# A change to a kernel

A Trainium2 kernel in raw Bass. Each change is traced through the code before it is run; then its result is given, and at the end why.

## The inputs

From the reference program:

~~~python
kernel_name = 'mk_xattn_seq_d4_seqx_r8_687a22'
~~~

The reference program's inputs, by name, type and shape:

~~~text
x: float32 [4, 256, 256]
ctx_2048: float32 [4, 64, 256]
mask_BxS2_ik0: int32 [4, 64]
mask_BxS2_bf1: bool [4, 64]
L0_xattn_q_w: float32 [256, 256]
L0_xattn_q_b: float32 [256]
L0_xattn_kv_w: float32 [256, 512]
L0_xattn_kv_b: float32 [512]
L0_xattn_out_w: float32 [256, 256]
L0_xattn_out_b: float32 [256]
L0_xattn_postnorm_w: float32 [256]
L0_xattn_mlp_w1: float32 [256, 1024]
L0_xattn_mlp_b1: float32 [1024]
L0_xattn_mlp_w2: float32 [1024, 256]
L0_xattn_mlp_b2: float32 [256]
L1_xattn_ln1_scale: float32 [256]
L1_xattn_ln1_offset: float32 [256]
L1_xattn_wq1: float32 [256, 2048]
L1_xattn_bq1: float32 [2048]
L1_xattn_wk1: float32 [256, 2048]
L1_xattn_bk1: float32 [2048]
L1_xattn_wv1: float32 [256, 2048]
L1_xattn_bv1: float32 [2048]
L1_xattn_wo1: float32 [2048, 256]
L1_xattn_bo1: float32 [256]
L1_xattn_bias_k1: float32 [1, 1, 16, 128]
L1_xattn_bias_v1: float32 [1, 1, 16, 128]
L1_xattn_ln2_scale: float32 [256]
L1_xattn_ln2_offset: float32 [256]
L1_xattn_wq2: float32 [256, 2048]
L1_xattn_bq2: float32 [2048]
L1_xattn_wk2: float32 [256, 2048]
L1_xattn_bk2: float32 [2048]
L1_xattn_wv2: float32 [256, 2048]
L1_xattn_bv2: float32 [2048]
L1_xattn_wo2: float32 [2048, 256]
L1_xattn_bo2: float32 [256]
L1_xattn_bias_k2: float32 [1, 1, 16, 128]
L1_xattn_bias_v2: float32 [1, 1, 16, 128]
L1_xattn_ln_mlp_scale: float32 [256]
L1_xattn_ln_mlp_offset: float32 [256]
L1_xattn_w_fc1: float32 [256, 1024]
L1_xattn_b_fc1: float32 [1024]
L1_xattn_w_fc2: float32 [1024, 256]
L1_xattn_b_fc2: float32 [256]
L2_xattn_ln1_w: float32 [256]
L2_xattn_ln1_b: float32 [256]
L2_xattn_q_w: float32 [256, 256]
L2_xattn_q_b: float32 [256]
L2_xattn_k_w: float32 [256, 256]
L2_xattn_k_b: float32 [256]
L2_xattn_v_w: float32 [256, 256]
L2_xattn_v_b: float32 [256]
L2_xattn_cproj_w: float32 [256, 256]
L2_xattn_cproj_b: float32 [256]
L2_xattn_ln2_w: float32 [256]
L2_xattn_ln2_b: float32 [256]
L2_xattn_fc_w: float32 [256, 1024]
L2_xattn_fc_b: float32 [1024]
L2_xattn_proj_w: float32 [1024, 256]
L2_xattn_proj_b: float32 [256]
L3_xattn_ln1_scale: float32 [256]
L3_xattn_ln1_offset: float32 [256]
L3_xattn_wq1: float32 [256, 2048]
L3_xattn_bq1: float32 [2048]
L3_xattn_wk1: float32 [256, 2048]
L3_xattn_bk1: float32 [2048]
L3_xattn_wv1: float32 [256, 2048]
L3_xattn_bv1: float32 [2048]
L3_xattn_wo1: float32 [2048, 256]
L3_xattn_bo1: float32 [256]
L3_xattn_bias_k1: float32 [1, 1, 16, 128]
L3_xattn_bias_v1: float32 [1, 1, 16, 128]
L3_xattn_ln2_scale: float32 [256]
L3_xattn_ln2_offset: float32 [256]
L3_xattn_wq2: float32 [256, 2048]
L3_xattn_bq2: float32 [2048]
L3_xattn_wk2: float32 [256, 2048]
L3_xattn_bk2: float32 [2048]
L3_xattn_wv2: float32 [256, 2048]
L3_xattn_bv2: float32 [2048]
L3_xattn_wo2: float32 [2048, 256]
L3_xattn_bo2: float32 [256]
L3_xattn_bias_k2: float32 [1, 1, 16, 128]
L3_xattn_bias_v2: float32 [1, 1, 16, 128]
L3_xattn_ln_mlp_scale: float32 [256]
L3_xattn_ln_mlp_offset: float32 [256]
L3_xattn_w_fc1: float32 [256, 1024]
L3_xattn_b_fc1: float32 [1024]
L3_xattn_w_fc2: float32 [1024, 256]
L3_xattn_b_fc2: float32 [256]
~~~

## The kernel

This version passes the check below. Parts that the changes do not touch are left out, as marked.

~~~python
import numpy as np
from contextlib import ExitStack
import concourse.bass as bass
from concourse import mybir
F32 = mybir.dt.float32
F32R = mybir.dt.float32r
I32 = mybir.dt.int32
U8 = mybir.dt.uint8
ACT = mybir.ActivationFunctionType
ALU = mybir.AluOpType
AX = mybir.AxisListType
P = 128
D = 256
DH = D // P
B = 4
S = 256
C = 64
TOK = B * S
TILES = TOK // P
H = 16
PAIRS = H // 2
HD = 16
HK = 128
F = 1024
FT = F // P
KEYS0 = S + C
VO = HD + 1
MASKED = -1.0e30
WIDTH = 4 * D
RING = 3
ATTN = [("L1", 1), ("L1", 2), ("L3", 1), ("L3", 2)]
COLS = {}
def _col(name, n):
    COLS[name] = (sum(w for _, w in COLS.values()), n)
# ... lines 35 to 60 left out
NCOLS = sum(w for _, w in COLS.values())
ROWS = ["L0_out_b", "L0_mlp_b2", "L1_b_fc2", "L2_cproj_b", "L2_proj_b", "L3_b_fc2"]
UPDATES = [("L0", TILES), ("M0", B), ("T0", TILES), ("T1", TILES), ("M1", B),
           ("L2", TILES), ("M2", B), ("T2", TILES), ("T3", TILES), ("M3", B)]
def rows_before(phase):
    n = 0
    for name, k in UPDATES:
        if name == phase:
            return n
        n += k
    return n
def norms_before(phase):
    n = 0
    for name, k in UPDATES[1:]:
        if name == phase:
            return n
        n += k
    return n
def build(nc, t):
    ctx = ExitStack()
    with ctx:
        def sb(name, shape, dt=F32):
            return ctx.enter_context(nc.sbuf_tensor(name, shape, dt))
        def sem(name):
            return ctx.enter_context(nc.semaphore(name))
# ... lines 86 to 99 left out
        arena = sb("arena", [P, 16384])
        A = arena[:, 0:8192].rearrange("p (d g r s k) -> p d g r s k", d=DH, g=2, r=PAIRS, s=4)
        VW = arena[:, 8192:16384].rearrange("p (b r n) -> p b r n", b=B, r=PAIRS)
# ... lines 103 to 106 left out
        vw0 = arena[:, 9728:10240].rearrange("p (d n) -> p d n", d=DH)
        ow0 = arena[:, 10240:10752].rearrange("p (d n) -> p d n", d=DH)
        copies_f = arena[:, 10752:11264].rearrange("p (w c n) -> p w c n", w=2, c=2)
        x0 = arena[:, 11264:13312].rearrange("p (t n) -> p t n", t=TILES)
        VC0 = arena[:, 13312:14336].rearrange("p (b r c) -> p b r c", b=B, r=PAIRS)
        prob0 = arena[:, 14336:14336 + 3 * 2 * KEYS0].rearrange("p (k n) -> p k n", k=3)
        HL = sb("HL", [P, DH, 2, KEYS0 + S], F32R)
        copies = sb("copies", [P, 2, 2, P], F32R)
        KQ = sb("KQ", [P, 3, 2, KEYS0], F32R)
        kq_full = sb("kq_full", [P, 2, KEYS0])
        KC = arena[:, 5632:9728].rearrange("p (m b n) -> p m b n", m=4, b=B)
        VC = sb("VC", [P, B, PAIRS, 2, VO])
        ctxD = sb("ctxD", [P, DH, B, 2 * C])
        Ab = sb("Ab", [P, DH, 2, H])
        cb = sb("cb", [2, 2, PAIRS, 4, C], F32R)
        cbb = sb("cbb", [2, 2, H], F32R)
        cb_round = sb("cb_round", [2, B * C + 1], F32R)
        VWb = sb("VWb", [VO, 2, D])
        bvz = sb("bvz", [P, H, VO])
        bo = sb("bo", [1, 4, D])
        ring = sb("ring", [P, RING, WIDTH])
        wp2 = ring[:, 0:2, :]
        vw2 = ring[:, 2, :].rearrange("p (w d n) -> p w d n", w=2, d=DH)
        w1 = sb("w1", [P, DH, F])
        w2 = sb("w2", [P, FT, D])
        KT = sb("KT", [P, 2, B * C + 1])
        split_a = HL[:, :, :, :].rearrange("p m c n -> p (m c n)")
        VT = split_a[:, 0:4 * B * C].rearrange("p (k c n) -> p k c n", k=2, c=2)
        wo = split_a[:, 4 * B * C:4 * B * C + 4 * D].rearrange("p (k c n) -> p k c n", k=2, c=2)
        bvs = KQ[:, :, :, :].rearrange("p k w n -> p (k w n)")[:, 0:2 * H * VO].rearrange("p (c n) -> p c n", c=2)
        z = sb("z", [P, 2, 2, D])
        hT = sb("hT", [P, 2, DH, 2 * P])
        stat = sb("stat", [P, 2, 2, 6])
        mv = sb("mv", [P, 2, 2, 2])
        var = sb("var", [P, 2, 2])
        rstd = sb("rstd", [P, 2, 2])
        neg_half = sb("neg_half", [P, 2])
        sq = sb("sq", [P, D])
        PN = H * C + H + 1
# ... lines 146 to 156 left out
        ps = ctx.enter_context(nc.psum_tensor("ps", [P, 8, 512], F32))
# ... lines 158 to 184 left out
        kq_ready = sem("kq_ready")
        pv0_ps = sem("pv0_ps")
        o0_ready = sem("o0_ready")
        rinv0_ready = sem("rinv0_ready")
        w0_pool = sem("w0_pool")
        t0_ps = sem("t0_ps")
        pt0_ready = sem("pt0_ready")
        kv_ps = sem("kv_ps")
        k_ready = sem("k_ready")
        kb_ready = sem("kb_ready")
        v_ready = sem("v_ready")
        v_rest = sem("v_rest")
        wo_ready = sem("wo_ready")
        wo_rest = sem("wo_rest")
        bv_ready = sem("bv_ready")
        bv_rest = sem("bv_rest")
        a_ps = sem("a_ps")
        a_ready = sem("a_ready")
        vw_ps = sem("vw_ps")
        vw_act = sem("vw_act")
        vw_dve = sem("vw_dve")
        head_used = sem("head_used")
        vwb_ps = sem("vwb_ps")
# ... lines 208 to 235 left out
        zmT_ps = sem("zmT_ps")
        hm_ready = sem("hm_ready")
        f1_ps = sem("f1_ps")
        hid_ready = sem("hid_ready")
        f2_ps = sem("f2_ps")
        dve_step = sem("dve_step")
        def col(name, i=0, n=1):
            at = COLS[name][0] + i
            return cols[:, at:at + n]
        HALF = H // 2 * C
        def jobs():
            out = []
            for b in range(B):
                out.append(("vc", 0, b, 0))
                for g in (2 * b, 2 * b + 1):
                    out.append(("v0", 0, g, 0))
            for m in range(4):
                out.append(("kc", 1, m, 0))
            for b in range(B):
                out.append(("vc", 1, b, 0))
            return out
        JOBS = jobs()
        NJ = len(JOBS)
        NJ0 = NJ - 8
        def job_bank(n):
            return 4 + n if n < 3 else 7 if n < NJ0 else (n - NJ0) % 7
        def act_jobs(n):
            return (n + 1) // 2
        BASE_BANK = (7, 7, 4, 5)
        OUT0 = 2 * PAIRS + 4
        block = ctx.enter_context(nc.Block())
        MLPS = {"M0": ("L0", 0), "M1": ("L1", 1), "M2": ("L2", 2), "M3": ("L3", 3)}
        @block.sync
        def _(sp):
# ... lines 270 to 283 left out
            def load_mlp(l):
                if l > 0:
                    sp.wait_ge(rows_done, rows_before(f"M{l - 1}") + B)
                sp.dma_start(w1[:, :, :], t["w1"][l]).then_inc(in_mlp, 16)
                sp.dma_start(w2[:, :, :], t["w2"][l]).then_inc(in_mlp, 16)
            def load_keys(a):
                if a > 0:
                    sp.wait_ge(vwb_ps, 2 * a - 1)
                sp.dma_start(bvz[:, :, :], t["bvz"][a]).then_inc(in_bv, 16)
                for h in range(H):
                    n = a * H + h
                    if n >= RING:
                        sp.wait_ge(head_used, n - RING + 1)
                    sp.dma_start(ring[:, n % RING, :], t["heads"][a, h]).then_inc(in_ring[n % RING], 16)
            load_mlp(0)
            load_keys(0)
# ... lines 300 to 314 left out
        def _(pool):
# ... lines 316 to 325 left out
            g.memset(prob[:, :, PN - 1:PN], 1.0).then_inc(pool_set, 1)
            pool.wait_ge(pool_set, 10)
            g.affine_select(out=ident[:, :], in_=ident[:, :], compare_op=ALU.not_equal, fill=1.0,
                            base=0, pattern=[[-1, P]], channel_multiplier=1).then_inc(pool_set, 1)
# ... lines 330 to 334 left out
            g.affine_select(out=perm[:, H:VO], in_=perm[:, H:VO], compare_op=ALU.not_equal, fill=1.0,
                            base=-H, pattern=[[-1, 1]], channel_multiplier=1).then_inc(pool_set, 1)
            g.memset(e16[:, HD:VO], 1.0).then_inc(pool_set, 1)
            g.memset(e16q[:, :].rearrange("p (q r) -> p q r", q=4)[:, :, HD:HD + 1], 1.0).then_inc(pool_set, 1)
            g.memset(e48[:, :].rearrange("p (q r) -> p q r", q=2)[:, :, 48:49], 1.0).then_inc(pool_set, 1)
            pool.wait_ge(pool_set, 17)
            g.memset(VC[0:C, :, :, 0, HD:VO], 1.0).then_inc(pool_set, 1)
            pool.wait_ge(pool_set, 18)
            g.memset(VC[C:P, :, :, 1, HD:VO], 1.0).then_inc(pool_set, 1)
            pool.wait_ge(pool_set, 19)
            g.memset(neg_half[:, :], -0.5).then_inc(consts_ready, 1)
            pool.wait_ge(consts_ready, 1)
            def add_row(dst, n, name):
                g.tensor_tensor(dst[:, n, :], x[:, n, :], brow[:, ROWS.index(name), :], ALU.add).then_inc(xb_ready, 1)
            pool.wait_ge(in_vec, 80)
            def keys(a, heads):
                for h in heads:
                    n = a * H + h
                    if n >= 2:
                        pool.wait_ge(a_ps, n - 1)
                    else:
                        pool.wait_ge(in_vec, 80)
                    l, i = ATTN[a]
                    g.tensor_copy(KT[:, n % 2, B * C:B * C + 1], col(f"{l}_bias_k{i}", h)).then_inc(kb_ready, 1)
                    if h == 0:
                        pool.wait_ge(bv_ready, a + 1)
                        g.tensor_tensor(bvs[:, 1, :], bvz[:, :, :].rearrange("p h c -> p (h c)"),
                                        bvs[:, 0, :].bitcast(F32), ALU.subtract).then_inc(bv_rest, 1)
                    pool.wait_ge(wo_ready, n + 1)
                    g.tensor_tensor(wo[:, n % 2, 1, :], ring[:, n % RING, 768:1024], wo[:, n % 2, 0, :].bitcast(F32),
                                    ALU.subtract).then_inc(wo_rest, 1)
            pool.wait_ge(in_w0, 16 * 4)
            for n in range(TILES * PAIRS):
                pool.wait_ge(rinv0_ready, n + 1)
                w = prob0[:, n % 3, :].rearrange("p (e c) -> p e c", e=2)
                g.tensor_tensor(w, w, rinv[:, n % 2, 0:2].unsqueeze(2).broadcast_to([P, 2, KEYS0]), ALU.mult)\
                    .then_inc(w0_pool, 1)
                if n < TILES:
                    add_row(x0, n, "L0_out_b")
            def power(phase, i, width):
                n, k = norms_before(phase) + i, i % 2
                pool.wait_ge(var_ready, n + 1)
                g.tensor_tensor(rstd[:, k, 0:width], var[:, k, 0:width], neg_half[:, 0:width], ALU.pow)\
                    .then_inc(rstd_ready, 1)
            def first_norms(a):
                power(f"T{a}", 0, 1)
                power(f"T{a}", 1, 1)
            def tokens(a):
                for n in range(TILES):
                    k = n % 2
                    if n + 2 < TILES:
                        power(f"T{a}", n + 2, 1)
                    pool.wait_ge(rinv_ready, 8 * a + n + 1)
                    pm = prob[:, k, 0:H // 2 * C].rearrange("p (h c) -> p h c", c=C)
                    g.tensor_tensor(pm, pm, rinv[:, k, 0:H // 2].unsqueeze(2).broadcast_to([P, H // 2, C]), ALU.mult)
                    pb = prob[:, k, H * C:H * C + H]
                    g.tensor_tensor(pb, pb, rinv[:, k, :], ALU.mult).then_inc(p_ready, 1)
            def mlp_rows(l, name):
                power(f"M{l}", 0, 2)
                power(f"M{l}", 1, 2)
                for b in range(B):
                    if 1 <= b < B - 1:
                        power(f"M{l}", b + 1, 2)
                    for n in (2 * b, 2 * b + 1):
                        if l > 0:
                            pool.wait_ge(zm_ready, l * B + b + 1)
                        add_row(x, n, name)
                    if l == 1 and b == 0:
                        pool.wait_ge(rows_done, rows_before("M1"))
                        g.memset(arena[:, 5632:9728], 0.0).then_inc(kc_clear, 1)
            pool.wait_ge(xb_ready, TILES)
            mlp_rows(0, "L0_mlp_b2")
            keys(0, range(2))
# ... lines 408 to 417 left out
            for n in range(TILES):
                if n + 2 < TILES:
                    power("L2", n + 2, 1)
                pool.wait_ge(z_ready, 2 * TILES + n + 1)
                add_row(x, n, "L2_cproj_b")
            mlp_rows(2, "L2_proj_b")
# ... lines 424 to 433 left out
        def _(pe):
            mm = nc.tensor.matmul
            def project(lo, hi):
                for n in range(lo, hi):
# ... lines 438 to 441 left out
                    if kind == "kc":
                        for d in range(DH):
                            mm(o[:, 0:B * C], wp2[:, d, 512 + i * P:512 + (i + 1) * P], ctxT[:, 0, d, :],
                               start=(d == 0), stop=False)
                        mm(o[:, 0:B * C], e16q[:, :], mask[0:1, l, :], start=False, stop=True).then_inc(proj_ps, 1)
                    elif kind == "vc":
                        w = vw0 if l == 0 else vw2[:, 0, :, :]
# ... lines 449 to 456 left out
            def attend0():
                N = TILES * PAIRS
                def pair_of(n):
                    return n // 2, n // 2 // PAIRS, (n // 2) % PAIRS, n % 2
                def base(t):
                    bank = BASE_BANK[t] if t < 4 else 7
                    b, m, w = t // 4, t // 2 % 2, t % 2
                    width = S if w else KEYS0
                    for d in range(DH):
                        last = mm(ps[:, bank, 0:width], w0[:, w, d, m * P:(m + 1) * P], kinT[:, d, b, KEYS0 - width:KEYS0],
                                  start=(d == 0), stop=(d == 1))
                    last.then_inc(base_ps, 1)
# ... lines 469 to 498 left out
                def turn(n):
                    pe.wait_ge(w0_pool, n + 1)
                    if n == 0:
                        pe.wait_ge(base_copied, 4)
                    if n >= 1:
                        pe.wait_ge(pt0_ready, n)
                    for c in range(5):
                        last = nc.tensor.transpose(ps[:, 4 + c // 4, (c % 4) * P:(c % 4 + 1) * P],
                                                   prob0[:, n % 3, c * P:(c + 1) * P], ident[:, :])
                    last.then_inc(t0_ps, 1)
# ... lines 509 to 525 left out
                def output(g):
                    if g == 0:
                        pe.wait_ge(in_w0, 16 * 4)
                    pe.wait_ge(o0_ready, PAIRS * (g // 2 + 1))
                    for d in range(DH):
                        last = mm(ps[:, 7, 256:512], oT0[:, g // 2 % 2, g % 2, d, :], ow0[:, d, :],
                                  start=(d == 0), stop=(d == 1))
                    last.then_inc(o_ps, 1)
                def bank7_read(i):
                    step, b = i % (2 * PAIRS), (i - OUT0) // (2 * PAIRS)
                    if i >= OUT0 and step in (4, 5):
                        pe.wait_ge(rows_done, 2 * b + step - 4 + 1)
                    elif 8 <= step < 12 and i // (2 * PAIRS) + 1 < B:
                        pe.wait_ge(base_copied, 4 * (i // (2 * PAIRS) + 1) + step - 8 + 1)
                    elif 12 <= step < 15 and i // (2 * PAIRS) + 1 < B:
                        n = 3 * (i // (2 * PAIRS) + 1) + step - 12
                        pe.wait_ge(proj_act if n % 2 == 0 else proj_dve, n // 2 + 1)
                    else:
                        pe.wait_ge(kq_ready, i + 5)
# ... lines 545 to 589 left out
                    pe.wait_ge(rows_done, g)
                    output(g)
            def heads_kv(a, h):
                n = a * H + h
                k, w = n % 2, ring[:, n % RING, :]
                pe.wait_ge(in_ring[n % RING], 16 * (n // RING + 1))
                if h >= 2:
                    pe.wait_ge(k_ready, n - 1)
                    pe.wait_ge(v_ready, n - 1)
                    pe.wait_ge(v_rest, n - 1)
                for d in range(DH):
                    mm(ps[:, k, 0:B * C], w[:, d * P:(d + 1) * P], ctxT[:, 0, d, :], start=(d == 0), stop=(d == 1))
                for d in range(DH):
                    last = mm(ps[:, k, 256:512], w[:, 256 + d * P:256 + (d + 1) * P], ctxT[:, h % 2, d, :],
                              start=(d == 0), stop=(d == 1))
                last.then_inc(kv_ps, 1)
            def turn_z(tile, n, bank=7):
                k = tile % 2
                pe.wait_ge(z_ready, n + 1)
                if n >= 1:
                    pe.wait_ge(h_ready, n)
                for d in range(DH):
                    last = nc.tensor.transpose(ps[:, bank, d * P:(d + 1) * P], z[:, k, 0, d * P:(d + 1) * P], ident[:, :])
                last.then_inc(zT_ps, 1)
            def keys(a, seq):
                l, i = ATTN[a]
                def products(h):
                    n = a * H + h
                    k, w = n % 2, ring[:, n % RING, :]
                    pe.wait_ge(k_ready, n + 1)
                    pe.wait_ge(kb_ready, n + 1)
                    if n >= 1:
                        pe.wait_ge(a_ready, n)
                    for d in range(DH):
                        mm(ps[:, 2 + d, 0:B * C + 1], w[:, 512 + d * P:512 + (d + 1) * P], KT[:, k, :], start=True, stop=True)
                    mm(ps[0:2, 4, 0:B * C + 1], col(f"{l}_bq{i}", 2 * h, 2), KT[:, k, :], start=True, stop=True).then_inc(a_ps, 1)
                    pe.wait_ge(v_rest, n + 1)
                    pe.wait_ge(wo_rest, n + 1)
                    if h == 0:
                        pe.wait_ge(rows_done, rows_before(f"T{a}"))
                    if n >= 2:
                        pe.wait_ge(vw_act, n - 1)
                        pe.wait_ge(vw_dve, n - 1)
                    for g in range(2):
                        for p, (c, e) in enumerate(((0, 0), (0, 1), (1, 0))):
                            last = mm(ps[:, 5 + k, g * D:(g + 1) * D], VT[:, k, c, g * P:(g + 1) * P], wo[:, k, e, :],
                                      start=(p == 0), stop=(p == 2))
                    last.then_inc(vw_ps, 1)
                    if h == 0:
                        pe.wait_ge(bv_rest, a + 1)
                    for p, (c, e) in enumerate(((0, 0), (0, 1), (1, 0))):
                        last = mm(ps[0:VO, 7, 0:D], bvs[:, c, h * VO:(h + 1) * VO], wo[:, k, e, :],
                                  start=(h == 0 and p == 0), stop=False)
                    last.then_inc(head_used, 1)
                for h in range(H):
                    if h >= 1 and h + 1 < H:
                        heads_kv(a, h + 1)
                    if h == 1:
                        pe.wait_ge(h_ready, seq * TILES + 1)
                    products(h)
                    if h == 0:
                        turn_z(0, seq * TILES, bank=6)
                mm(ps[0:VO, 7, 0:D], e16[:, :], bo[:, a, :], start=False, stop=True).then_inc(vwb_ps, 1)
            def tokens(a, seq):
                base = seq * TILES
                pe.wait_ge(a_ready, H * (a + 1))
                pe.wait_ge(ones_ready, 1)
                def odd_bias_rows():
                    pe.wait_ge(vwb_ready, 2 * a + 1)
                    pe.wait_ge(vw_act, H * (a + 1))
                    pe.wait_ge(vw_dve, H * (a + 1))
                    mm(ps[0:VO, 6, 0:D], perm[:, :], VWb[:, 0, :], start=True, stop=True).then_inc(vwb_ps, 1)
                def scores(g):
                    n, k, b = base + g, g % 2, g // 2
# ... lines 664 to 680 left out
                    for d in range(DH):
                        mm(ps[:, 2, 0:H], hT[:, k, d, 0:P], Ab[:, d, b % 2, :], start=(d == 0), stop=False)
                    mm(ps[:, 2, 0:H], ones_r[:, :], cbb[:, b % 2, :], start=False, stop=True).then_inc(s_ps, 1)
                def turn_p(g):
                    n, k = base + g, g % 2
                    pe.wait_ge(p_ready, 8 * a + g + 1)
                    pe.wait_ge(p_half, 8 * a + g + 1)
                    if n >= 1:
                        pe.wait_ge(pT_act, n)
                    if 8 * a + g >= 1:
                        pe.wait_ge(pT_dve, 8 * a + g)
                    for c in range(PAIRS):
                        nc.tensor.transpose(ps[:, 3 + c // 4, (c % 4) * P:(c % 4 + 1) * P],
                                            prob[:, k, c * P:(c + 1) * P], ident[:, :])
                    nc.tensor.transpose(ps[0:VO, 5, 0:P], prob[:, k, H * C:PN], ident[:, :]).then_inc(pT_ps, 1)
                def output(g):
                    n, k, b = base + g, g % 2, g // 2
                    pe.wait_ge(pT_act, n + 1)
                    pe.wait_ge(pT_dve, 8 * a + g + 1)
                    if g == 0:
                        pe.wait_ge(vwb_ready, 2 * a + 2)
                    if g >= 1:
                        pe.wait_ge(rows_done, rows_before(f"T{a}") + g)
                    for c in range(PAIRS):
                        mm(ps[:, 6, 0:D], pT[:, k, c, :], VW[:, b, c, :], start=(c == 0), stop=False)
                    mm(ps[:, 6, 0:D], pT[0:VO, k, 8, :], VWb[:, b % 2, :], start=False, stop=True).then_inc(o_ps, 1)
                for i in range(TILES + 1):
                    if i < TILES:
# ... lines 709 to 728 left out
                def queries(g):
                    pe.wait_ge(h_ready, base + g + 1)
                    if g >= 1:
                        pe.wait_ge(q_ready, g)
                    for m in range(4):
                        for d in range(DH):
                            last = mm(ps[:, 4, m * P:(m + 1) * P], wp2[:, d, m * P:(m + 1) * P], hT[:, g % 2, d, 0:P],
                                      start=(d == 0), stop=(d == 1))
                    last.then_inc(q_ps, 1)
                def scores(g):
                    k, b = g % 2, g // 2
                    pe.wait_ge(q_ready, g + 1)
                    for m in range(4):
                        last = mm(ps[:, m, 0:4 * C], qT2[:, k, m, :], KC[:, m, b, :], start=True, stop=True)
                    last.then_inc(s_ps, 1)
                def turn_p(g):
                    n, k = base + g, g % 2
                    pe.wait_ge(e_ready, n + 1)
                    pe.wait_ge(pT_act, n)
                    for c in range(PAIRS):
                        last = nc.tensor.transpose(ps[:, 5 + c // 4, (c % 4) * P:(c % 4 + 1) * P],
                                                   prob[:, k, c * P:(c + 1) * P], ident[:, :])
                    last.then_inc(pT_ps, 1)
                def values(g):
                    n, k, b = base + g, g % 2, g // 2
                    pe.wait_ge(pT_act, n + 1)
                    for r in range(PAIRS):
                        at = 256 + r % 4 * 2 * VO
                        last = mm(ps[:, r // 4, at:at + 2 * VO], pT[:, k, r, :],
                                  VC[:, b, r, :, :].rearrange("p e c -> p (e c)"), start=True, stop=True)
                    last.then_inc(pv_ps, 1)
                def output(g):
                    pe.wait_ge(oT_ready, g + 1)
                    for d in range(DH):
                        last = mm(ps[:, 3, 256:512], oT[:, g % 2, d, :], vw2[:, 1, d, :], start=(d == 0), stop=(d == 1))
                    last.then_inc(o_ps, 1)
# ... lines 765 to 806 left out
                def turn(b):
                    k = b % 2
                    pe.wait_ge(zm_ready, base + b + 1)
                    if b >= 1:
                        pe.wait_ge(hm_ready, base + b)
                    for d in range(DH):
                        for u in range(2):
                            last = nc.tensor.transpose(ps[:, 4, d * 256 + u * P:d * 256 + (u + 1) * P],
                                                       z[:, k, u, d * P:(d + 1) * P], ident[:, :])
                    last.then_inc(zmT_ps, 1)
                def up(b):
                    k = b % 2
                    pe.wait_ge(hm_ready, base + b + 1)
                    for f in range(FT):
                        if b >= 1 and f % 2 == 0:
                            pe.wait_ge(hid_ready, (base + b - 1) * FT + f + 2)
                        for d in range(DH):
                            last = mm(ps[:, f // 2, (f % 2) * 256:(f % 2 + 1) * 256], w1[:, d, f * P:(f + 1) * P],
                                      hT[:, k, d, :], start=(d == 0), stop=(d == 1))
                        last.then_inc(f1_ps, 1)
                        if f == FT // 2 - 1 and b + 1 < B:
                            turn(b + 1)
                def down(b):
                    k = b % 2
                    pe.wait_ge(hid_ready, (base + b + 1) * FT)
                    if b >= 1:
                        pe.wait_ge(rows_done, rows_before(f"M{l}") + b)
                    for u in range(2):
                        for f in range(FT):
                            last = mm(ps[:, 5 + u, 0:D], hid[:, k, f, u * P:(u + 1) * P], w2[:, f, :],
                                      start=(f == 0), stop=(f == FT - 1))
                    last.then_inc(f2_ps, 1)
# ... lines 839 to 885 left out
        def _(act):
            a_ = nc.scalar.activation
            def copy(out, in_, bias):
                if bias is None:
                    return a_(out, in_, ACT.Copy)
                return a_(out, in_, ACT.Identity, bias=bias)
            act.wait_ge(in_vec, 80)
            def base0(t):
                m, w = t // 2 % 2, t % 2
                width = S if w else KEYS0
                act.wait_ge(base_ps, t + 1)
                if t >= 2:
                    act.wait_ge(hl_ready, t - 1)
                bank = BASE_BANK[t] if t < 4 else 7
                a_(kq_full[:, t % 2, 0:width], ps[:, bank, 0:width], ACT.Identity,
                   bias=col("L0_q_b" if w else "L0_k_b", m)).then_inc(base_copied, 1)
            def spread0(n):
                pair, w = n // 2, n % 2
                width = S if w else KEYS0
                act.wait_ge(kq_ps, n + 1)
                if pair >= 3:
                    act.wait_ge(s0_ps, 2 * (pair - 3) + 2)
                a_(KQ[:, pair % 3, w, 0:width], ps[:, 7, 0:width], ACT.Identity,
                   bias=col("row48") if w else col("zero")).then_inc(kq_ready, 1)
            def exp0(n):
                act.wait_ge(nb_ready, n + 1)
                if n >= 2:
                    act.wait_ge(rinv0_ready, n - 1)
                if n >= 3:
                    act.wait_ge(t0_ps, n - 2)
                for e in range(2):
                    j = 2 * (n % 2) + e
                    last = a_(prob0[:, n % 3, e * KEYS0:(e + 1) * KEYS0], ps[:, j, 0:KEYS0], ACT.Exp,
                              bias=nb[:, n % 2, 1, e:e + 1], scale=1.0 / HD, accum_out=sm[:, n % 2, e:e + 1])
                last.then_inc(p0_ready, 1)
            def values0(pair):
                b, rr, m = pair // PAIRS, pair % 4, pair // 4 % 2
                at = slice(32 * rr, 32 * rr + 32)
                act.wait_ge(pv0_ps, 2 * pair + 2)
                if b >= 2:
                    act.wait_ge(o_ps, 2 * (b - 1))
                c = COLS["L0_v_b"][0] + m
                a_(oT0[at, b % 2, :, m, :], ps[at, 6, 0:2 * P].rearrange("p (u n) -> p u n", u=2), ACT.Identity,
                   bias=cols[at, c:c + 1]).then_inc(o0_ready, 1)
            def turned_o(n, bias, at):
                k = n % 2
                act.wait_ge(oT_ps, n + 1)
                for d in range(DH):
                    last = a_(oT[:, k, d, :], ps[:, 7, at + d * P:at + (d + 1) * P], ACT.Identity, bias=col(bias, d))
                last.then_inc(oT_ready, 1)
            N = TILES * PAIRS
            def job0(n):
                act.wait_ge(proj_ps, n + 1)
                job_out(act, copy, n).then_inc(proj_act, 1)
# ... lines 940 to 961 left out
            def scaled(n, scale, offset, bank=7):
                k = n % 2
                act.wait_ge(zT_ps, n + 1)
                for d in range(DH):
                    last = a_(hT[:, k, d, 0:P], ps[:, bank, d * P:(d + 1) * P], ACT.Identity,
                              scale=col(scale, d), bias=col(offset, d))
                last.then_inc(h_ready, 1)
            def mlp(l, scale, offset, bias, gelu):
                base = l * B
                def turned(b):
                    k = b % 2
                    act.wait_ge(zmT_ps, base + b + 1)
                    for d in range(DH):
                        last = a_(hT[:, k, d, :], ps[:, 4, d * 256:(d + 1) * 256], ACT.Identity,
                                  scale=col(scale, d), bias=col(offset, d))
                    last.then_inc(hm_ready, 1)
                turned(0)
                for b in range(B):
                    if b >= 2:
                        act.wait_ge(f2_ps, base + b - 1)
                    for f in range(FT):
                        if f % 2 == 0:
                            act.wait_ge(f1_ps, (base + b) * FT + f + 2)
                        a_(hid[:, b % 2, f, :], ps[:, f // 2, (f % 2) * 256:(f % 2 + 1) * 256], gelu,
                           bias=col(bias, f)).then_inc(hid_ready, 1)
                        if f == FT // 2 - 1 and b + 1 < B:
                            turned(b + 1)
            def keys(a, seq):
                l, i = ATTN[a]
                act.wait_ge(in_bv, 16 * (a + 1))
                if a > 0:
                    act.wait_ge(head_used, a * H)
                a_(bvs[:, 0, :], bvz[:, :, :].rearrange("p h c -> p (h c)"), ACT.Copy).then_inc(bv_ready, 1)
                for step in range(H + 1):
                    n = a * H + step
                    k = n % 2
                    if step < H:
                        act.wait_ge(kv_ps, n + 1)
                        if n >= 2:
                            act.wait_ge(a_ps, n - 1)
                        a_(KT[:, k, 0:B * C], ps[:, k, 0:B * C], ACT.Identity, bias=col(f"{l}_bk{i}", step))\
                            .then_inc(k_ready, 1)
                        if n >= 2:
                            act.wait_ge(vw_ps, n - 1)
                        a_(VT[:, k, 0, :], ps[:, k, 256:512], ACT.Identity, bias=col(f"{l}_bv{i}", step))\
                            .then_inc(v_ready, 1)
                        if n >= 2:
                            act.wait_ge(head_used, n - 1)
                        a_(wo[:, k, 0, :], ring[:, n % RING, 768:1024], ACT.Copy).then_inc(wo_ready, 1)
                    if step >= 1:
                        n, h = n - 1, step - 1
                        act.wait_ge(vw_ps, n + 1)
                        a_(VW[C:P, 1 - h % 2:B:2, h // 2, :], ps[C:P, 5 + n % 2, :].rearrange("p (g n) -> p g n", g=2),
                           ACT.Copy).then_inc(vw_act, 1)
                    if step == 1:
                        scaled(seq * TILES, f"{l}_ln{i}_scale", f"{l}_ln{i}_offset", bank=6)
            def tokens(a, seq):
                base = seq * TILES
                l, i = ATTN[a]
                for g in range(TILES + 1):
                    if g >= 1:
                        n, k = base + g - 1, (g - 1) % 2
                        act.wait_ge(pT_ps, n + 1)
                        a_(pT[:, k, 0:4, :], ps[:, 3, :].rearrange("p (c n) -> p c n", c=4), ACT.Copy).then_inc(pT_act, 1)
                    if g + 1 < TILES:
                        scaled(base + g + 1, f"{l}_ln{i}_scale", f"{l}_ln{i}_offset")
                    if g < TILES:
                        n, k = base + g, g % 2
                        act.wait_ge(sub_half, 8 * a + g + 1)
                        a_(prob[:, k, 0:HALF], prob[:, k, 0:HALF], ACT.Exp, scale=float(HK) ** -0.5).then_inc(e_half, 1)
                        act.wait_ge(s_used, n + 1)
                        a_(prob[:, k, HALF:H * C + H], prob[:, k, HALF:H * C + H], ACT.Exp, scale=float(HK) ** -0.5)\
# ... lines 1034 to 1075 left out
        def _(dve):
            v = nc.vector
            steps = [0]
            def link(ins):
                steps[0] += 1
                ins.then_inc(dve_step, 1)
                dve.wait_ge(dve_step, steps[0])
            def copy(out, in_, bias):
                if bias is None:
                    return v.tensor_copy(out, in_)
                return v.tensor_scalar(out, in_, bias, None, ALU.add)
# ... lines 1087 to 1092 left out
            def split0(t):
                b, m, w = t // 4, t // 2 % 2, t % 2
                width = S if w else KEYS0
                at = slice(KEYS0, KEYS0 + S) if w else slice(0, KEYS0)
                dve.wait_ge(base_copied, t + 1)
                if b >= 1:
                    dve.wait_ge(kq_ps, 2 * (PAIRS * (b - 1) + 4 * m + 3) + w + 1)
                full = kq_full[:, t % 2, 0:width]
                v.tensor_copy(HL[:, m, 0, at], full).then_inc(hl_step, 1)
                dve.wait_ge(hl_step, t + 1)
                v.tensor_tensor(HL[:, m, 1, at], full, HL[:, m, 0, at].bitcast(F32), ALU.subtract).then_inc(hl_ready, 1)
            def job0(n):
                dve.wait_ge(proj_ps, n + 1)
                job_out(dve, copy, n).then_inc(proj_dve, 1)
# ... lines 1107 to 1111 left out
            def max0(n):
                dve.wait_ge(s0_ps, n + 1)
                if n >= 2:
                    dve.wait_ge(p0_ready, n - 1)
                j = 2 * (n % 2)
                link(v.tensor_reduce(nb[:, n % 2, 0, :], ps[:, j:j + 2, 0:KEYS0], AX.X, ALU.max))
                v.tensor_scalar(nb[:, n % 2, 1, :], nb[:, n % 2, 0, :], -1.0 / HD, None, ALU.mult).then_inc(nb_ready, 1)
            def copy0(n):
                dve.wait_ge(t0_ps, n + 1)
                if n >= 2:
                    dve.wait_ge(pv0_ps, n - 1)
                v.tensor_copy(pT[:, n % 2, 0:5, :].rearrange("p c n -> p (c n)"),
                              ps[:, 4:6, :].rearrange("p q n -> p (q n)")[:, 0:5 * P]).then_inc(pt0_ready, 1)
            def invert0(n):
                k = n % 2
                dve.wait_ge(p0_ready, n + 1)
                if n >= 2:
                    dve.wait_ge(w0_pool, n - 1)
                v.reciprocal(rinv[:, k, 0:2], sm[:, k, 0:2]).then_inc(rinv0_ready, 1)
            def rows0(g):
                dve.wait_ge(o_ps, g + 1)
                dve.wait_ge(xb_ready, g + 1)
                v.tensor_tensor(x0[:, g, :], ps[:, 7, 256:512], x0[:, g, :], ALU.add).then_inc(rows_done, 1)
            N = TILES * PAIRS
            for i in range(N + 4):
# ... lines 1137 to 1151 left out
            def spread(src, k, u, rms):
                if rms:
                    link(v.tensor_tensor_reduce(sq[:, :], src, src, 1.0 / D, 0.0, ALU.mult, ALU.add, mv[:, k, u, 1:2]))
                else:
                    link(v.bn_stats(stat[:, k, u, :], src))
                    link(v.bn_aggr(mv[:, k, u, :], stat[:, k, u, :]))
                return v.tensor_scalar(var[:, k, u:u + 1], mv[:, k, u, 1:2], 1e-6 if rms else 1e-5, None, ALU.add)
            def normalise(dst, src, k, u, rms):
                if rms:
                    return v.tensor_scalar(dst, src, rstd[:, k, u:u + 1], None, ALU.mult)
                return v.tensor_scalar(dst, src, mv[:, k, u, 0:1], rstd[:, k, u:u + 1], ALU.subtract, ALU.mult)
            def mlp_spread(l, b):
                src, rms = (x0, True) if l == 0 else (x, False)
                for u in range(2):
                    last = spread(src[:, 2 * b + u, :], b % 2, u, rms)
                last.then_inc(var_ready, 1)
            def mlp_z(l, b):
                src, rms = (x0, True) if l == 0 else (x, False)
                k = b % 2
                if b >= 2:
                    dve.wait_ge(zmT_ps, l * B + b - 1)
                dve.wait_ge(rstd_ready, norms_before(f"M{l}") + b + 1)
                for u in range(2):
                    last = normalise(z[:, k, u, :], src[:, 2 * b + u, :], k, u, rms)
                last.then_inc(zm_ready, 1)
# ... lines 1177 to 1193 left out
            def first_z2():
                tile_spread(0)
                tile_spread(1)
                for g in range(2):
                    tile_z("L2", 2 * TILES + g, g)
                    tile_spread(g + 2)
            CBP = COLS["cb_parts"][0]
            def keys(a, seq):
                dve.wait_ge(rows_done, rows_before(f"T{a}"))
                tile_spread(0)
                tile_spread(1)
                l, i = ATTN[a]
                def values_rest(h):
                    n = a * H + h
                    dve.wait_ge(v_ready, n + 1)
                    v.scalar_tensor_tensor(VT[:, n % 2, 1, :], ps[:, n % 2, 256:512], col(f"{l}_bv{i}", h),
                                           VT[:, n % 2, 0, :].bitcast(F32), ALU.add, ALU.subtract).then_inc(v_rest, 1)
                values_rest(0)
                tile_z(f"T{a}", seq * TILES, 0)
                for h in range(H):
                    n = a * H + h
                    k, par = n % 2, h % 2
                    if h + 1 < H:
                        values_rest(h + 1)
                    dve.wait_ge(a_ps, n + 1)
                    slots = slice(0, 4, 3) if par == 0 else slice(1, 3)
                    for d in range(DH):
# ... lines 1221 to 1224 left out
                    def parts(dst, lo, hi, fold):
                        return v.scalar_tensor_tensor(dst, fold(ps[0:2, 4, lo:hi]), cols[0:2, CBP:CBP + 1],
                                                      fold(cb_round[:, lo:hi].bitcast(F32)), ALU.mult, ALU.add)
# ... lines 1228 to 1238 left out
                dve.wait_ge(vwb_ps, 2 * a + 1)
                v.tensor_copy(VWb[:, 0, :], ps[0:VO, 7, 0:D]).then_inc(vwb_ready, 1)
            def tile_spread(g):
                spread(x[:, g, :], g % 2, 0, False).then_inc(var_ready, 1)
            def tile_z(phase, n, g):
                k = g % 2
                if n >= 2:
                    dve.wait_ge(zT_ps, n - 1)
                dve.wait_ge(rstd_ready, norms_before(phase) + g + 1)
                normalise(z[:, k, 0, :], x[:, g, :], k, 0, False).then_inc(z_ready, 1)
            def tokens(a, seq):
                base = seq * TILES
                for g in range(TILES + 1):
# ... lines 1252 to 1263 left out
                    if g >= 1:
                        dve.wait_ge(pT_ps, n)
                        v.tensor_copy(pT[:, 1 - k, 4:8, :], ps[:, 4, :].rearrange("p (c n) -> p c n", c=4))
                        v.tensor_copy(pT[0:VO, 1 - k, 8, :], ps[0:VO, 5, 0:P]).then_inc(pT_dve, 1)
                    if g == TILES and a % 2 == 1:
                        mlp_z(a, 0)
                    if g < TILES:
# ... lines 1271 to 1273 left out
                        def of(stats, half):
                            return stats[:, k, half * H // 2:(half + 1) * H // 2].unsqueeze(2)\
                                .broadcast_to([P, H // 2, C])
                        dve.wait_ge(s_ps, n + 1)
                        link(v.tensor_reduce(mx[:, k, H // 2:H], main[1], AX.X, ALU.max))
                        link(v.tensor_tensor(mx2[:, k, :], mx[:, k, :], ps[:, 2, 0:H], ALU.max))
                        v.tensor_tensor(pm[0], main[0], of(mx2, 0), ALU.subtract).then_inc(sub_half, 1)
                        v.tensor_tensor(pm[1], main[1], of(mx2, 1), ALU.subtract)
                        v.tensor_tensor(pb, ps[:, 2, 0:H], mx2[:, k, :], ALU.subtract).then_inc(s_used, 1)
                        if g == 0:
                            dve.wait_ge(vwb_ps, 2 * a + 2)
                            v.tensor_copy(VWb[:, 1, :], ps[0:VO, 6, 0:D]).then_inc(vwb_ready, 1)
                        dve.wait_ge(e_half, 8 * a + g + 1)
                        v.tensor_reduce(sm[:, k, 0:H // 2], pm[0], AX.X, ALU.add)
# ... lines 1288 to 1293 left out
                    if g >= 1:
                        dve.wait_ge(o_ps, TILES + base + g)
                        v.tensor_tensor(x[:, g - 1, :], ps[:, 6, 0:D], x[:, g - 1, :], ALU.add).then_inc(rows_done, 1)
            def attend2(seq):
                base = seq * TILES
# ... lines 1299 to 1303 left out
                def queries(g):
                    dve.wait_ge(q_ps, g + 1)
                    v.tensor_tensor(qT2[:, g % 2, :, :], ps[:, 4, :].rearrange("p (m n) -> p m n", m=4),
                                    col("L2_q_b", 0, 4).unsqueeze(2).broadcast_to([P, 4, P]), ALU.add)\
                        .then_inc(q_ready, 1)
                def values(g):
                    k = g % 2
                    dve.wait_ge(pv_ps, g + 1)
                    o = ps[:, 0:2, 256:256 + PAIRS * VO].rearrange("p q (h c) -> p q h c", h=PAIRS)
                    rk = rinv[:, k, :].rearrange("p (q h) -> p q h", q=2)
                    link(v.reciprocal(rk, o[:, :, :, HD]))
                    v.tensor_tensor(on[:, k, :].rearrange("p (q h c) -> p q h c", q=2, h=PAIRS), o[:, :, :, 0:HD],
                                    rk.unsqueeze(3).broadcast_to([P, 2, PAIRS, HD]), ALU.mult).then_inc(on_ready, 1)
                tile_z("L2", base + 2, 2)
                queries(0)
                for i in range(TILES + 3):
# ... lines 1320 to 1336 left out
                    if i >= 3:
                        g = i - 3
                        dve.wait_ge(o_ps, TILES + base + g + 1)
                        dve.wait_ge(xb_ready, TILES * XB_AT["L2"] + g + 1)
                        v.tensor_tensor(x[:, g, :], ps[:, 3, 256:512], x[:, g, :], ALU.add).then_inc(rows_done, 1)
                    if i + 1 < TILES:
                        queries(i + 1)
# ... lines 1344 to 1347 left out
            XB_AT = {"M0": 1, "M1": 2, "L2": 3, "M2": 4, "M3": 5}
# ... lines 1349 to 1366 left out
def _halves(w):
    return np.ascontiguousarray(np.asarray(w).reshape(-1, P, w.shape[-1]).transpose(1, 0, 2))
def _padded(w):
    out = np.zeros((w.shape[0], H, 32), w.dtype)
    out[:, :, :HD] = w.reshape(w.shape[0], H, HD)
    return out.reshape(w.shape[0], H * 32)
def _copies():
    out = np.zeros((4, 2, HD, 2, 2, 2, 4, HD), np.float32)
    for w, blocks in enumerate(("HLH", "HHL")):
        for j, part in enumerate(blocks):
            for e in range(2):
                for c in range(HD):
                    out[:, e, c, w, "HL".index(part), e, j, c] = 1.0
    return out.reshape(P, 2, 2, P)
def _padded_bias(v, row16):
    out = np.zeros((H, 32), v.dtype)
    out[:, :HD] = v.reshape(H, HD)
    out[:, HD] = row16
    return out.reshape(4, P).T
# ... lines 1386 to 1425 left out
        wo = i[f"{l}_wo{k}"].reshape(H, HK, D)
# ... lines 1427 to 1451 left out
def kernel(**inputs):
# ... lines 1453 to 1456 left out
    for name, a in _layout(inputs).items():
        a = np.ascontiguousarray(a)
        arrays[f"in_{name}_dram"] = a
        t[name] = nc.dram_tensor(f"in_{name}_dram", a.shape, mybir.dt.from_np(a.dtype), kind="ExternalInput").ap()
    t["mask_i"] = t["mask_i"].broadcast_to([P, B * C])
    t["brow"] = t["brow"].unsqueeze(0).broadcast_to([P, len(ROWS), D])
    out = nc.dram_tensor("out_0_dram", (B, S, D), F32, kind="ExternalOutput").ap()
# ... lines 1464 to 1468 left out
~~~

## The check

Each version is built for the chip and then run in the instruction-level simulator with its race detector on. The run must end, and the outputs must be finite and agree with the reference within bounds. A version can fail by a data race, a semaphore race, a deadlock, NaN or inf, wrong values, a read of memory that it has not written, or a refusal by the build. The simulator fills memory that was never written with NaN and refuses most reads of bytes that still belong to an earlier tile.

## Change 1, to the kernel above

~~~diff
--- before.py
+++ after.py
@@ -113,7 +113,7 @@
         HL = sb("HL", [P, DH, 2, KEYS0 + S], F32R)
         copies = sb("copies", [P, 2, 2, P], F32R)
         KQ = sb("KQ", [P, 3, 2, KEYS0], F32R)
-        kq_full = sb("kq_full", [P, 2, KEYS0])
+        kq_full = arena[:, 1024:1024 + 2 * KEYS0].rearrange("p (k n) -> p k n", k=2)
         KC = arena[:, 5632:9728].rearrange("p (m b n) -> p m b n", m=4, b=B)
         VC = sb("VC", [P, B, PAIRS, 2, VO])
         ctxD = sb("ctxD", [P, DH, B, 2 * C])
@@ -129,11 +129,14 @@
         vw2 = ring[:, 2, :].rearrange("p (w d n) -> p w d n", w=2, d=DH)
         w1 = sb("w1", [P, DH, F])
         w2 = sb("w2", [P, FT, D])
-        KT = sb("KT", [P, 2, B * C + 1])
+        KW = B * C + 2
         split_a = HL[:, :, :, :].rearrange("p m c n -> p (m c n)")
         VT = split_a[:, 0:4 * B * C].rearrange("p (k c n) -> p k c n", k=2, c=2)
-        wo = split_a[:, 4 * B * C:4 * B * C + 4 * D].rearrange("p (k c n) -> p k c n", k=2, c=2)
-        bvs = KQ[:, :, :, :].rearrange("p k w n -> p (k w n)")[:, 0:2 * H * VO].rearrange("p (c n) -> p c n", c=2)
+        KT = split_a[:, 4 * B * C:4 * B * C + 4 * KW].rearrange("p (k c n) -> p k c n", k=2, c=2)
+        split_b = KQ[:, :, :, :].rearrange("p k w n -> p (k w n)")
+        bvs = split_b[:, 0:2 * H * VO].rearrange("p (c n) -> p c n", c=2)
+        bqs = split_b[:, 2 * H * VO:2 * H * VO + 4 * H].rearrange("p (c n) -> p c n", c=2)
+        ww = sb("ww", [P, 2, 2, 2 * D], F32R)
         z = sb("z", [P, 2, 2, D])
         hT = sb("hT", [P, 2, DH, 2 * P])
         stat = sb("stat", [P, 2, 2, 6])
@@ -191,11 +194,13 @@
         pt0_ready = sem("pt0_ready")
         kv_ps = sem("kv_ps")
         k_ready = sem("k_ready")
+        k_rest = sem("k_rest")
+        kb_round = sem("kb_round")
         kb_ready = sem("kb_ready")
         v_ready = sem("v_ready")
         v_rest = sem("v_rest")
-        wo_ready = sem("wo_ready")
-        wo_rest = sem("wo_rest")
+        ww_ready = sem("ww_ready")
+        ww_rest = sem("ww_rest")
         bv_ready = sem("bv_ready")
         bv_rest = sem("bv_rest")
         a_ps = sem("a_ps")
@@ -242,6 +247,7 @@
         def col(name, i=0, n=1):
             at = COLS[name][0] + i
             return cols[:, at:at + n]
+        PASSES = ((0, 0), (0, 1), (1, 0))
         HALF = H // 2 * C
         def jobs():
             out = []
@@ -355,14 +361,20 @@
                     else:
                         pool.wait_ge(in_vec, 80)
                     l, i = ATTN[a]
-                    g.tensor_copy(KT[:, n % 2, B * C:B * C + 1], col(f"{l}_bias_k{i}", h)).then_inc(kb_ready, 1)
+                    one = slice(B * C, KW)
+                    bias_key = col(f"{l}_bias_k{i}", h).broadcast_to([P, 2])
+                    g.tensor_copy(KT[:, n % 2, 0, one], bias_key).then_inc(kb_round, 1)
+                    pool.wait_ge(kb_round, n + 1)
+                    g.tensor_tensor(KT[:, n % 2, 1, one], bias_key, KT[:, n % 2, 0, one].bitcast(F32), ALU.subtract)\
+                        .then_inc(kb_ready, 1)
                     if h == 0:
                         pool.wait_ge(bv_ready, a + 1)
+                        g.tensor_tensor(bqs[:, 1, :], col(f"{l}_bq{i}", 0, 2 * H), bqs[:, 0, :].bitcast(F32), ALU.subtract)
                         g.tensor_tensor(bvs[:, 1, :], bvz[:, :, :].rearrange("p h c -> p (h c)"),
                                         bvs[:, 0, :].bitcast(F32), ALU.subtract).then_inc(bv_rest, 1)
-                    pool.wait_ge(wo_ready, n + 1)
-                    g.tensor_tensor(wo[:, n % 2, 1, :], ring[:, n % RING, 768:1024], wo[:, n % 2, 0, :].bitcast(F32),
-                                    ALU.subtract).then_inc(wo_rest, 1)
+                    pool.wait_ge(ww_ready, n + 1)
+                    g.tensor_tensor(ww[:, n % 2, 1, :], ring[:, n % RING, 512:1024], ww[:, n % 2, 0, :].bitcast(F32),
+                                    ALU.subtract).then_inc(ww_rest, 1)
             pool.wait_ge(in_w0, 16 * 4)
             for n in range(TILES * PAIRS):
                 pool.wait_ge(rinv0_ready, n + 1)
@@ -596,6 +608,7 @@
                 if h >= 2:
                     pe.wait_ge(k_ready, n - 1)
                     pe.wait_ge(v_ready, n - 1)
+                    pe.wait_ge(k_rest, n - 1)
                     pe.wait_ge(v_rest, n - 1)
                 for d in range(DH):
                     mm(ps[:, k, 0:B * C], w[:, d * P:(d + 1) * P], ctxT[:, 0, d, :], start=(d == 0), stop=(d == 1))
@@ -616,29 +629,34 @@
                 def products(h):
                     n = a * H + h
                     k, w = n % 2, ring[:, n % RING, :]
-                    pe.wait_ge(k_ready, n + 1)
+                    pe.wait_ge(k_rest, n + 1)
                     pe.wait_ge(kb_ready, n + 1)
+                    pe.wait_ge(ww_rest, n + 1)
+                    if h == 0:
+                        pe.wait_ge(bv_rest, a + 1)
                     if n >= 1:
                         pe.wait_ge(a_ready, n)
                     for d in range(DH):
-                        mm(ps[:, 2 + d, 0:B * C + 1], w[:, 512 + d * P:512 + (d + 1) * P], KT[:, k, :], start=True, stop=True)
-                    mm(ps[0:2, 4, 0:B * C + 1], col(f"{l}_bq{i}", 2 * h, 2), KT[:, k, :], start=True, stop=True).then_inc(a_ps, 1)
+                        for p, (c, e) in enumerate(PASSES):
+                            mm(ps[:, 2 + d, 0:KW], ww[:, k, c, d * P:(d + 1) * P], KT[:, k, e, :],
+                               start=(p == 0), stop=(p == 2))
+                    for p, (c, e) in enumerate(PASSES):
+                        last = mm(ps[0:2, 4, 0:KW], bqs[:, c, 2 * h:2 * h + 2], KT[:, k, e, :],
+                                  start=(p == 0), stop=(p == 2))
+                    last.then_inc(a_ps, 1)
                     pe.wait_ge(v_rest, n + 1)
-                    pe.wait_ge(wo_rest, n + 1)
                     if h == 0:
                         pe.wait_ge(rows_done, rows_before(f"T{a}"))
                     if n >= 2:
                         pe.wait_ge(vw_act, n - 1)
                         pe.wait_ge(vw_dve, n - 1)
                     for g in range(2):
-                        for p, (c, e) in enumerate(((0, 0), (0, 1), (1, 0))):
-                            last = mm(ps[:, 5 + k, g * D:(g + 1) * D], VT[:, k, c, g * P:(g + 1) * P], wo[:, k, e, :],
+                        for p, (c, e) in enumerate(PASSES):
+                            last = mm(ps[:, 5 + k, g * D:(g + 1) * D], VT[:, k, c, g * P:(g + 1) * P], ww[:, k, e, D:2 * D],
                                       start=(p == 0), stop=(p == 2))
                     last.then_inc(vw_ps, 1)
-                    if h == 0:
-                        pe.wait_ge(bv_rest, a + 1)
-                    for p, (c, e) in enumerate(((0, 0), (0, 1), (1, 0))):
-                        last = mm(ps[0:VO, 7, 0:D], bvs[:, c, h * VO:(h + 1) * VO], wo[:, k, e, :],
+                    for p, (c, e) in enumerate(PASSES):
+                        last = mm(ps[0:VO, 7, 0:D], bvs[:, c, h * VO:(h + 1) * VO], ww[:, k, e, D:2 * D],
                                   start=(h == 0 and p == 0), stop=False)
                     last.then_inc(head_used, 1)
                 for h in range(H):
@@ -991,6 +1009,7 @@
                 act.wait_ge(in_bv, 16 * (a + 1))
                 if a > 0:
                     act.wait_ge(head_used, a * H)
+                a_(bqs[:, 0, :], col(f"{l}_bq{i}", 0, 2 * H), ACT.Copy)
                 a_(bvs[:, 0, :], bvz[:, :, :].rearrange("p h c -> p (h c)"), ACT.Copy).then_inc(bv_ready, 1)
                 for step in range(H + 1):
                     n = a * H + step
@@ -999,7 +1018,7 @@
                         act.wait_ge(kv_ps, n + 1)
                         if n >= 2:
                             act.wait_ge(a_ps, n - 1)
-                        a_(KT[:, k, 0:B * C], ps[:, k, 0:B * C], ACT.Identity, bias=col(f"{l}_bk{i}", step))\
+                        a_(KT[:, k, 0, 0:B * C], ps[:, k, 0:B * C], ACT.Identity, bias=col(f"{l}_bk{i}", step))\
                             .then_inc(k_ready, 1)
                         if n >= 2:
                             act.wait_ge(vw_ps, n - 1)
@@ -1007,7 +1026,7 @@
                             .then_inc(v_ready, 1)
                         if n >= 2:
                             act.wait_ge(head_used, n - 1)
-                        a_(wo[:, k, 0, :], ring[:, n % RING, 768:1024], ACT.Copy).then_inc(wo_ready, 1)
+                        a_(ww[:, k, 0, :], ring[:, n % RING, 512:1024], ACT.Copy).then_inc(ww_ready, 1)
                     if step >= 1:
                         n, h = n - 1, step - 1
                         act.wait_ge(vw_ps, n + 1)
@@ -1206,6 +1225,8 @@
                 def values_rest(h):
                     n = a * H + h
                     dve.wait_ge(v_ready, n + 1)
+                    v.scalar_tensor_tensor(KT[:, n % 2, 1, 0:B * C], ps[:, n % 2, 0:B * C], col(f"{l}_bk{i}", h),
+                                           KT[:, n % 2, 0, 0:B * C].bitcast(F32), ALU.add, ALU.subtract).then_inc(k_rest, 1)
                     v.scalar_tensor_tensor(VT[:, n % 2, 1, :], ps[:, n % 2, 256:512], col(f"{l}_bv{i}", h),
                                            VT[:, n % 2, 0, :].bitcast(F32), ALU.add, ALU.subtract).then_inc(v_rest, 1)
                 values_rest(0)
~~~

### Trace

**1. The hunks in order.**
- `kq_full` moves into `arena[:, 1024:1664]`, since 2*KEYS0 is 640 words.
- KT becomes F32R, split in two parts, with KW = 258, inside HL at 1024:2056. The old `wo` goes. `bqs` takes KQ words 544:608. A new `ww` is [P,2,2,512].
- Semaphores `k_rest`, `kb_round`, `ww_ready` and `ww_rest` come in. `wo_ready` and `wo_rest` go. PASSES is named.
- Pool `keys`: two writes of the bias key, the `bqs` remainder, and the `ww` remainder over ring words 512:1024.
- PE `heads_kv`: one more wait. PE `products`: three-pass matmuls into banks 2, 3, 4, with two waits moved up.
- ACT `keys`: a `bqs` copy, KT part 0, and a wider `ww` copy.
- DVE `values_rest`: KT part 1 from bank n%2, incrementing `k_rest`.

**2. Bounds of the views.** HL holds 2*2*576 = 2304 words. VT takes 0:1024 and KT takes 1024 + 4*258 = 2056, so both fit. KQ holds 3*2*320 = 1920 words; `bvs` ends at 544 and `bqs` at 608. A 258-column output is 1032 bytes, inside a 2 KiB bank. No overlap among the new views.

**3. kq_full in the arena.** Which words do `w0` and `kinT` hold? Lines 103 to 106 are left out. The printed attend0 views begin at 9728 (`vw0`), so none of them meets 1024:1664. A covers these words: is A written while `kq_full` is live? ACT writes `kq_full` in `base0`, and DVE reads it in `split0`. The A writes follow DVE's `a_ps` wait in `keys`, after attend0 in DVE's own stream. ACT's writes precede `base_copied`, which `split0` awaits. So the later reuse is ordered, but the hidden views cannot be judged from the page.

**4. First KT writes over HL.** For n = 0 and 1 Pool waits only on `in_vec`, satisfied long before. Could Pool write HL while attend0 reads it? Pool reaches `keys(0, range(2))` after `mlp_rows(0, ...)`, whose b = 2 trip runs `power("M0", 3, 2)`. That needs `var_ready` from `mlp_spread(0, 3)`, which reads x0 tiles 6 and 7. Those were written by `rows0(6)` and `rows0(7)` after `o_ps` 7 and 8. The last output needs `o0_ready` for every pair, hence `pv0_ps`, hence every matmul on HL and KQ. The Trainium skill's TensorE page says matmuls complete in program order, so Pool's write is behind all PE reads of HL. DVE's own HL reads in `split0` precede `hl_ready` and the scores built from it. The `power` call closes it.

ACT's first KT write waits for `kv_ps` 1, whose matmuls come after attend0's on the PE, as the bank use requires; their exact call site is hidden.

**5. KT through the loop.** Take n = 2, k = 0. Pool waits `a_ps` >= 1, so products(0) has finished reading KT[0]. It writes columns 256:258 of part 0, waits `kb_round` >= 3, and writes part 1. Only Pool increments `kb_round`, one at a time with a wait each, so the count is unambiguous. ACT waits `kv_ps` 3 and `a_ps` 1 and writes columns 0:256. DVE waits `v_ready` 3, which ACT raises on the VT write after the KT write. ACT is a strict FIFO, so KT part 0 is there.

Is DVE's write of part 1 ordered after PE's read? ACT's `a_ps` wait precedes `v_ready`, so the chain carries it. products(2) waits `k_rest` 3 and `kb_ready` 3. All 258 columns of both parts are then written by named writers. At n = 63 the counts are 64 and the `a_ps` wait is 62, the same pattern.

**6. PSUM banks.** DVE now reads bank n%2 twice. ACT's two reads of that bank end at `v_ready`; its next step uses the other bank. PE rewrites bank k in `heads_kv(h)` after `k_rest` n-1 and `v_rest` n-1. At a = 1, h = 0 there is no such wait, but products(14) already waited for `v_rest` 15 on the same PE stream. No collision appears there.

**7. ww and the ring.** ACT writes `ww[:, k, 0]` after `head_used` n-1, the last read in products(n-2). Pool writes part 1 after `ww_ready` n+1. PE waits `ww_rest` n+1 before any read. Ring slot reuse waits `head_used`, and `head_used` follows `ww_rest`, so ACT's and Pool's reads of words 512:1024 are done before the DMA refills them. No remaining line waits on `wo_ready` in the printed text.

**8. bqs.** ACT writes `bqs` part 0 without an increment, then `bvs` with `bv_ready`; FIFO order covers it. Pool's `bqs` subtraction has no increment of its own, and `bv_rest` is on the next instruction. Each Q7 core takes its share of instructions in turn, and the increment needs all eight to finish, so `bv_rest` covers both. PE waits `bv_rest` a+1 before the first use. At a = 1 ACT first waits `head_used` 16, after PE's last `bqs` read. Columns 0:32 of `bq` match the old `2 * h, 2` use. Over KQ, ACT's write follows `values0` of the last pair, which waits on PE's final values.

**9. Deadlock from the earlier waits.** products(0) needs `k_rest` 1, `kb_ready` 1, `ww_rest` 1 and `bv_rest` 1 before any `a_ps`. DVE runs `values_rest(0)` before its first `a_ps` wait. Its earlier wait `rows_before("T0")` is met by rows whose matmuls lie earlier in the PE stream, since products(0) always waited on that count too. Pool at n = 0 needs `bv_ready` and `ww_ready` 1, both in ACT's step 0, which needs only `kv_ps` 1. Pool at n = 1 needs `ww_ready` 2, raised in ACT's step 1 before its `vw_ps` wait. Pool at n = 2 needs `a_ps` 1, which needs nothing of n = 2. For a = 1, n = 16 needs `a_ps` 15. No cycle.

**10. Operands and numbers.** Both operands of each new matmul are F32R, and KW is even. Pool touches SBUF only; DVE has one PSUM input. Terms hi*hi, hi*lo and lo*hi accumulate with start on p = 0 and stop on p = 2; the dropped lo*lo is tiny. Column 257 duplicates the bias key and no printed line reads it.

**11. Space.** Freed: 2560 + 2056 bytes. Added: 8192. Net growth is 3576 bytes per partition. The total cannot be formed, since lines 86 to 99 and 146 to 156 are left out.

**12. Weighing.** The riskiest new access is Pool's early KT write over HL, closed by `power("M0", 3, 2)` ahead of it. What stays open is the hidden arena views at 1024:1664 and the space total. No printed line shows a fault, so the forecast is a pass.

Verdict before the run: it passes the check (chance of passing: 77 in 100).

### Result

The version passed the check.

## Why change 1 passed

A near version failed with a data race:

~~~text
PsumBankConflict: PSUM bank conflict (core 0): DVE READ(ps) and the earlier Activation READ(ps) both use PSUM bank 0, partitions 0-31, and nothing orders them: the earlier instruction is Activation instruction #296 and engine DVE is only synchronized with Activation instructions through #295.
Prior Instruction I-7979 : ACT Activation out=[dt.float32r@HL_set:[[2304, 128], [1, 256]]] in=[dt.float32@ps_set+256:[[4096, 128], [1, 256]], dt.float32@cols_set+48:[[407, 128], [1, 1]], 1, 0] func=ActivationFunctionType.Identity  update:S[v_ready]++1
[cut]
~~~

From that version to this one:

~~~diff
--- before.py
+++ after.py
@@ -1225,8 +1225,7 @@
                 def values_rest(h):
                     n = a * H + h
-                    dve.wait_ge(k_ready, n + 1)
+                    dve.wait_ge(v_ready, n + 1)
                     v.scalar_tensor_tensor(KT[:, n % 2, 1, 0:B * C], ps[:, n % 2, 0:B * C], col(f"{l}_bk{i}", h),
                                            KT[:, n % 2, 0, 0:B * C].bitcast(F32), ALU.add, ALU.subtract).then_inc(k_rest, 1)
-                    dve.wait_ge(v_ready, n + 1)
                     v.scalar_tensor_tensor(VT[:, n % 2, 1, :], ps[:, n % 2, 256:512], col(f"{l}_bv{i}", h),
                                            VT[:, n % 2, 0, :].bitcast(F32), ALU.add, ALU.subtract).then_inc(v_rest, 1)
~~~

Most easily broken is the new DVE read of `ps[:, n % 2, 0:B * C]` for the KT remainder. ACT reads the same bank twice in each step: columns 0:256 for KT, raising `k_ready`, then columns 256:512 for VT, raising `v_ready`. The columns differ, but the bank and partitions are the same. DVE needs only the KT value, yet `dve.wait_ge(v_ready, n + 1)` stands ahead of both DVE reads. It places them after ACT's second read and, through ACT's FIFO, after its first.

The near version waited there on `k_ready`. Its message names I-7979, whose input `ps_set+256` and update `S[v_ready]++1` make it the VT read, in bank 0. DVE was synchronized only through #295, and the VT read is #296. The DVE instruction is cut from the message; it is likely the KT remainder, the DVE read moved behind `k_ready`.

The deciding rule is in the message and in the Trainium skill's PSUM page: two engines may not use one bank and quadrant together, reads against reads and disjoint columns included. The skill page measured `PSUM_COLLISION` for ScalarE and VectorE reads overlapping. The near version on a chip: not run.

The trace in hindsight. Step 6 decided it: "ACT's two reads of that bank end at `v_ready`", with step 5 quoting DVE's wait. Step 12 named Pool's early HL write as riskiest instead.

Step 9, "both in ACT's step 0, which needs only `kv_ps` 1": `bv_ready` is raised before the loop, after `act.wait_ge(in_bv, 16 * (a + 1))`. No cycle follows. Step 10, "no printed line reads it": the matmuls take `KT[:, k, e, :]`, all 258 columns, so column 257 of KT is read; its output column has no printed reader.

The arena overlap in step 3 and the space total in step 11 rested on left-out lines, as did call sites in steps 4, 8 and 9. The pass settles the arena overlap and the space for build and simulator.

To carry over. When an engine gains a read of a PSUM bank and quadrant that another engine reads in several instructions, check that every one of those reads is ordered before or after it, not only the one that made its operand.
